# A change to a kernel

A Trainium2 kernel in Tile. Each change is traced through the code before it is run; then its result is given, and at the end why.

## The inputs

From the reference program:

~~~python
kernel_name = 'mk_adj_ffn_d2_adj_256_08e486'
~~~

The reference program's inputs, by name, type and shape:

~~~text
x: float32 [4096, 256]
adj: int32 [4096, 4096]
L0_gnn_W: float32 [4, 256, 64]
L0_gnn_a1: float32 [4, 64]
L0_gnn_a2: float32 [4, 64]
L0_ffn_ln_w: float32 [256]
L0_ffn_ln_b: float32 [256]
L0_ffn_W: float32 [256, 256]
L0_ffn_b: float32 [256]
L1_gnn_t: float32 []
L1_gnn_W1: float32 [4, 256, 64]
L1_gnn_a1: float32 [4, 128]
L1_gnn_W2: float32 [4, 256, 64]
L1_gnn_a2: float32 [4, 128]
L1_ffn_router_w1: float32 [256, 128]
L1_ffn_router_b1: float32 [128]
L1_ffn_router_w2: float32 [128, 6]
L1_ffn_router_b2: float32 [6]
L1_ffn_expert_w1: float32 [6, 256, 256]
L1_ffn_expert_b1: float32 [6, 256]
L1_ffn_expert_w2: float32 [6, 256, 256]
L1_ffn_expert_b2: float32 [6, 256]
L1_ffn_expert_w3: float32 [6, 256, 256]
L1_ffn_expert_b3: float32 [6, 256]
~~~

## The kernel

This version passes the check below. Parts that the changes do not touch are left out, as marked.

~~~python
import functools
import math
from contextlib import ExitStack
import concourse.bass as bass
import concourse.tile as tile
from concourse import mybir
from concourse.masks import make_identity
from concourse._compat import with_exitstack
F32 = mybir.dt.float32
BF16 = mybir.dt.bfloat16
F16 = mybir.dt.float16
I32 = mybir.dt.int32
I8 = mybir.dt.int8
F8 = mybir.dt.float8e4
AF = mybir.ActivationFunctionType
OP = mybir.AluOpType
AX = mybir.AxisListType
PSUM = bass.MemoryType.PSUM
DRAM = bass.MemoryType.DRAM
P = 128
C = 256
KC = C // P
H = 4
D = C // H
E = 6
G = 4
EPS = 1e-5
LEAK = 0.2
ONE8 = float(0x38)
FFN_STEPS = 30
DV = D + 1
SCALE = 2.0**-4
LOW = 2.0**11
TINY = 1e-30
def bcast_rows(ap, n=P):
    return bass.AP(tensor=ap.tensor, offset=ap.offset, ap=[[0, n]] + [list(x) for x in ap.ap])
@with_exitstack
def gnn_ffn_kernel(ctx: ExitStack, tc: tile.TileContext, a: dict, out: bass.AP):
    nc = tc.nc
    x, adj = a["x"], a["adj"]
    N = x.shape[0]
    NT = N // P
    NG = NT // G
    GR = G * P
    NJ = NT // 2
    TR = 2 * P
    NJC = NT // 8
    const = ctx.enter_context(tc.tile_pool(name="const", bufs=1))
    keep = ctx.enter_context(tc.tile_pool(name="keep", bufs=1))
    stream = ctx.enter_context(tc.tile_pool(name="stream", bufs=4))
    dram = ctx.enter_context(tc.tile_pool(name="dram", bufs=1, space=DRAM))
    ident = const.tile([P, P], F32, name="ident")
    make_identity(nc, ident)
    mone = const.tile([P, 1], F32, name="mone")
    nc.gpsimd.memset(mone, -1.0)
    ones = const.tile([2 * H, P], F32, name="ones")
    nc.gpsimd.memset(ones, 1.0)
    lnscale = const.tile([P, 1], F32, name="lnscale")
    nc.gpsimd.memset(lnscale, math.log(SCALE * LOW))
    mhalf = const.tile([P, G], F32, name="mhalf")
    nc.gpsimd.memset(mhalf, -0.5)
    edges = dram.tile([NJC, G, P, 4, 8, TR], F8, name="edges")
    fd = dram.tile([2 * H, N], F32, name="fd")
    x1d = dram.tile([N, C], F32, name="x1d")
    x2d = dram.tile([N, C], F32, name="x2d")
    h1d = dram.tile([N, C], F32, name="h1d")
    x3d = dram.tile([N, C], F32, name="x3d")
    def rows_of(t, g):
        return t[g * GR : (g + 1) * GR, :].rearrange("(r p) c -> p r c", p=P)
    ahead = {}
    def rows_in():
        return stream.tile([P, G * C], F32, name="rows")
    def load_ahead(src, g, view=rows_of):
        t = rows_in().rearrange("p (r c) -> p r c", c=C)
        nc.sync.dma_start(t, view(src, g))
        ahead[g] = t
    def over_std(pool, src):
        st = pool.tile([P, G, 6], F32, name="ln_st")
        mv = pool.tile([P, G, 2], F32, name="ln_mv")
        for r in range(G):
            nc.vector.bn_stats(st[:, r, :], src[:, r, :])
        for r in range(G):
            nc.vector.bn_aggr(mv[:, r, :], st[:, r, :])
        rstd = pool.tile([P, G], F32, name="ln_rstd")
        nc.vector.tensor_scalar(rstd, mv[:, :, 1], EPS, None, op0=OP.add)
        nc.gpsimd.tensor_tensor(rstd, rstd, mhalf, OP.pow)
        return rstd, mv
    def transposed(psum, src, name="tp"):
        ps = psum.tile([P, KC, GR], F32, name=name)
        for k in range(KC):
            for r in range(G):
                nc.tensor.transpose(ps[:, k, r * P : (r + 1) * P], src[:, r, k * P : (k + 1) * P], ident)
        return ps
    mean = const.tile([P, P], F32, name="mean")
    nc.gpsimd.memset(mean, 1.0 / C)
    def weights(tag, W, a_src, a_dst, norm):
        w = keep.tile([P, KC, C + 2 * H], F32, name=f"{tag}_w")
        def load(pool):
            for k in range(KC):
                nc.scalar.dma_start(
                    w[:, k, :C].rearrange("p (h o) -> p h o", h=H),
                    W[:, k * P : (k + 1) * P, :].rearrange("h p o -> p h o"),
                )
            ab = pool.tile([P, 2, H, D], F32, name=f"{tag}_ab")
            nc.scalar.dma_start(ab[:, 0], bcast_rows(a_src))
            nc.scalar.dma_start(ab[:, 1], bcast_rows(a_dst))
            return ab
        def make(pool, small_ps, ab):
            prod = pool.tile([P, 2, H, D], F32, name="prod")
            for k in range(KC):
                wk = w[:, k, :C].rearrange("p (h o) -> p h o", h=H)
                for s in range(2):
                    nc.vector.tensor_tensor(prod[:, s], wk, ab[:, s], OP.mult)
                nc.vector.tensor_reduce(
                    w[:, k, C:].rearrange("p (s h) -> p s h", s=2), prod, axis=AX.X, op=OP.add
                )
            if norm:
                pt = small_ps()[:, : C + 2 * H]
                for k in range(KC):
                    nc.tensor.matmul(pt, mean, w[:, k, :], start=(k == 0), stop=(k == KC - 1))
                for k in range(KC):
                    nc.vector.tensor_tensor(w[:, k, :], w[:, k, :], pt, OP.subtract)
        return w, (load, make)
    def attention(tag, src, norm, w, others, chunks, first, ends, following):
        starts = [sum(chunks[:c]) for c in range(len(chunks))]
        CM = max(chunks)
        with ExitStack() as scope:
            lay = scope.enter_context(tc.tile_pool(name=f"{tag}_lay", bufs=1))
            vals = lay.tile([P, NT, H, 2, 2, DV], F16, name="vals")
            r = lay.tile([P, NT, H], F32, name="r")
            nf2 = lay.tile([P, NT, H], F32, name="nf2")
            hs = lay.tile([P, 1, H, DV], F32, name="hs")
            mask = scope.enter_context(tc.tile_pool(name=f"{tag}_mask", bufs=4))
            fpool = scope.enter_context(tc.tile_pool(name=f"{tag}_f", bufs=2))
            end = None if first else scope.enter_context(tc.tile_pool(name=f"{tag}_end", bufs=1))
            masks, f1b = {}, {}
            pieces = scope.enter_context(tc.tile_pool(name=f"{tag}_pieces", bufs=2)) if first else None
            def load_f1(c, h):
                n0, w = starts[c] * P, chunks[c] * P
                f1b[c, h] = fpool.tile([P, CM * P], F32, name="f1b")
                nc.sync.dma_start(f1b[c, h][:, :w], bcast_rows(fd[h, n0 : n0 + w]))
            def load_mask(c, g):
                m = masks[c, g] = mask.tile([P, 4, 8, TR], F8, name="m")
                nc.sync.dma_start(m, edges[c, g])
            arow, prow = {}, {}
            def load_piece(c, n):
                g, part = n // 4, n % 4
                i0 = c * CM * P + part * TR
                arow[n] = pieces.tile([P, 2, 8 * P], I32, name="rows_a", bufs=3)
                nc.sync.dma_start(
                    arow[n],
                    adj[i0 : i0 + TR, g * 8 * P : (g + 1) * 8 * P].rearrange("(p s) n -> p s n", s=2),
                )
            def to_bytes(n):
                prow[n] = pieces.tile([P, 8 * P, 2], I8, name="rows_p", bufs=2)
                nc.vector.tensor_scalar(
                    prow[n].rearrange("p n s -> p s n"), arow.pop(n), 0, ONE8, op0=OP.is_gt, op1=OP.mult
                )
            def turn(dst, n):
                nc.sync.dma_start_transpose(
                    dst.rearrange("p j n -> p (j n)").bitcast(BF16).rearrange("p (j n) -> p j n", j=8),
                    prow.pop(n).rearrange("p n s -> p (n s)").bitcast(BF16),
                )
            def first_masks(n):
                g, part = n // 4, n % 4
                if part == 0:
                    masks[0, g] = mask.tile([P, 4, 8, TR], F8, name="m")
                to_bytes(n)
                turn(masks[0, g][:, part], n)
                if part == 3:
                    nc.sync.dma_start(edges[0, g], masks[0, g])
            with ExitStack() as ps:
                prep = ps.enter_context(tc.tile_pool(name=f"{tag}_prep", bufs=1))
                work = ps.enter_context(tc.tile_pool(name=f"{tag}_pw", bufs=2))
                ps_h = ps.enter_context(tc.tile_pool(name=f"{tag}_pph", bufs=1, space=PSUM))
                ps_s = ps.enter_context(tc.tile_pool(name=f"{tag}_pps", bufs=1, space=PSUM))
                ps_m = ps.enter_context(tc.tile_pool(name=f"{tag}_ppm", bufs=1, space=PSUM))
                sums = ps_m.tile([P, C], F32, name="sums") if norm else None
                ps_t = ps.enter_context(tc.tile_pool(name=f"{tag}_ppt", bufs=1, space=PSUM))
                xs = None if norm else prep.tile([P, KC, NG], F32, name="xs")
                fs = prep.tile([P, NT, 2 * H], F32, name="fs")
                mb = prep.tile([P, 1, H], F32, name="mb")
                rows, xTs, halves, stds = {}, {}, {}, {}
                def small_ps():
                    return ps_s.tile([P, 512], F32, name="sp")
                def load(g):
                    if g in ahead:
                        rows[g] = ahead.pop(g)
                    else:
                        load_ahead(src, g)
                        rows[g] = ahead.pop(g)
                def columns(g):
# ... lines 193 to 196 left out
                    xT = xTs[g] = work.tile([P, KC, GR], F32, name="xT")
                    if norm:
                        nc.scalar.copy(xT, pt)
                    else:
                        for k in range(KC):
                            nc.scalar.activation(
                                xT[:, k, :], pt[:, k, :], AF.Identity, accum_out=xs[:, k, g : g + 1]
                            )
                def greatest():
                    fm = prep.tile([P, 2 * H], F32, name="fm")
                    nc.vector.tensor_reduce(fm, fs[:, :G, :].rearrange("p t s -> p s t"), axis=AX.X, op=OP.max)
                    pt = small_ps()
                    nc.tensor.transpose(pt[: 2 * H, :P], fm, ident)
                    fx = prep.tile([2 * H, 1], F32, name="fx")
                    nc.vector.tensor_reduce(fx, pt[: 2 * H, :P], axis=AX.X, op=OP.max)
                    dm = prep.tile([2 * H, 2 * H], F32, name="dm")
                    nc.vector.tensor_scalar(dm, ident[: 2 * H, : 2 * H], fx, None, op0=OP.mult)
                    pt = small_ps()
                    nc.tensor.matmul(pt[:, : 2 * H], ones, dm, start=True, stop=True)
                    nc.vector.tensor_copy(mb[:, 0, :], pt[:, H : 2 * H])
                def products(g):
                    xT = xTs.pop(g)
                    phs = []
                    for i in range(G):
                        if i % 2 == 0:
                            phs.append(ps_h.tile([P, 2, 512], F32, name=f"ph{i // 2}"))
# ... lines 223 to 231 left out
                    hc = work.tile([P, G, C], F32, name="hc", bufs=1)
                    for i, ph in enumerate(phs):
                        t = g * G + 2 * i
                        f = ph[:, :, C : C + 2 * H]
                        if norm:
# ... lines 237 to 239 left out
                            )
                        else:
                            nc.vector.tensor_copy(fs[:, t : t + 2, :], f)
                        nc.scalar.copy(hc[:, 2 * i : 2 * i + 2, :], ph[:, :, :C])
                    if g == 0:
                        greatest()
                    gm = work.tile([P, G, H], F32, name="gm")
                    nc.vector.tensor_tensor(gm, fs[:, at, H:], mb.to_broadcast([P, G, H]), OP.subtract)
                    bd = work.tile([P, 2, G, H], F32, name="bd")
                    for part in range(2):
                        nc.scalar.activation(bd[:, part], gm, AF.Exp, bias=lnscale, scale=LEAK if part else 1.0)
                    pt = small_ps()
                    nc.tensor.transpose(
                        pt[: G * 2 * H, :P], fs[:, at, :].rearrange("p t s -> p (t s)"), ident
                    )
                    rows.pop(g)
                    if sums is not None:
                        for i in range(G):
                            nc.tensor.matmul(
                                sums,
                                stds[g][:, i : i + 1].to_broadcast([P, P]),
                                hc[:, i, :],
                                start=(g == 0 and i == 0),
                                stop=(g == NG - 1 and i == G - 1),
                            )
                    rt = work.tile([G * 2 * H, P], F32, name="rt")
# ... lines 266 to 268 left out
                    )
                    if (g + 1) * G == -(-chunks[0] // G) * G:
                        load_f1(0, 0)
                    b = bd
                    if norm:
                        b = work.tile([P, 2, G, H], F32, name="b")
                        nc.gpsimd.tensor_tensor(
                            b, bd, stds.pop(g)[:, None, :, None].to_broadcast([P, 2, G, H]), OP.mult
                        )
                    nc.gpsimd.tensor_scalar(nf2[:, at, :], fs[:, at, H:], -1.0, None, op0=OP.mult)
                    return hc, bd, b
                def upper(g, hc, bd, b):
                    at = slice(g * G, (g + 1) * G)
                    vs = []
                    for part in range(2):
                        v = halves[g, part] = work.tile([P, G, H, DV], F32, name="v", bufs=4)
                        nc.gpsimd.tensor_copy(v[:, :, :, D : D + 1], bd[:, part, :, :, None])
                        vs.append(v)
                    for part in range(2):
                        nc.vector.tensor_tensor(
                            vs[part][:, :, :, :D],
                            hc.rearrange("p i (h o) -> p i h o", h=H),
                            b[:, part, :, :, None].to_broadcast([P, G, H, D]),
                            OP.mult,
                        )
                    for part in range(2):
                        nc.scalar.activation(vals[:, at, :, part, 0, :], vs[part], AF.Copy, scale=1.0 / LOW)
                def lower(g):
                    at = slice(g * G, (g + 1) * G)
                    for part in range(2):
                        nc.vector.scalar_tensor_tensor(
                            vals[:, at, :, part, 1, :].rearrange("p t h c -> p (t h) c"),
                            vals[:, at, :, part, 0, :].rearrange("p t h c -> p (t h) c"),
                            -LOW,
                            halves.pop((g, part)).rearrange("p t h c -> p (t h) c"),
                            op0=OP.mult,
                            op1=OP.add,
                        )
                if first:
                    load_piece(0, 0)
                load(0)
                load(1)
                if first:
                    for n in (1, 2):
                        load_piece(0, n)
                if not first:
                    load_mask(0, 0)
                late = [functools.partial(make, prep, small_ps, get(prep)) for get, make in others]
                for g in range(NG + 2):
# ... lines 318 to 325 left out
                    if g < 2:
                        columns(g)
                    if g == 0 and late:
                        late.pop(0)()
                    if 1 <= g <= NG:
                        upper(g - 1, *now)
                    if first:
                        for n in range(2 * g, min(2 * g + 2, 16)):
                            first_masks(n)
                            if n + 3 < 16:
                                load_piece(0, n + 3)
                    elif g in (2, 4, 6):
                        load_mask(0, g // 2)
                    if g in (3, 5) and late:
                        late.pop(0)()
                nc.vector.tensor_tensor(r, fs[:, :, :H], mb.to_broadcast([P, NT, H]), OP.add)
                nc.scalar.activation(r, r, AF.Exp, scale=1.0 - LEAK)
                pt = sums
                if sums is None:
                    xt = prep.tile([P, KC], F32, name="xt")
                    nc.vector.tensor_reduce(xt, xs, axis=AX.X, op=OP.add)
                    xsb = prep.tile([P, KC, P], F32, name="xsb")
                    nc.gpsimd.tensor_copy(xsb, xt[:, :, None].to_broadcast([P, KC, P]))
                    pt = small_ps()
                    for k in range(KC):
                        nc.tensor.matmul(pt[:, :C], xsb[:, k, :], w[:, k, :C], start=(k == 0), stop=(k == KC - 1))
                nc.scalar.activation(
                    hs[:, 0, :, :D], pt[:, :C].rearrange("p (h o) -> p h o", h=H), AF.Copy, scale=TINY
                )
                nc.gpsimd.memset(hs[:, 0, :, D : D + 1], TINY * N)
            if first:
                end = scope.enter_context(tc.tile_pool(name=f"{tag}_end", bufs=1))
            work = scope.enter_context(tc.tile_pool(name=f"{tag}_work", bufs=2))
            ps_o = scope.enter_context(tc.tile_pool(name=f"{tag}_pso", bufs=1, space=PSUM))
            units = [(c, h, q) for c in range(len(chunks)) for h in range(H) for q in range(NJ)]
            steps, accs = {}, {}
            def step_of(at, s):
                if at >= len(units):
                    return
                c, h, q = units[at]
                if s == 0:
                    steps[at] = work.tile([P, 4, 2, TR], I8, name="st", bufs=4)
                out, f1, f2 = steps[at][:, :, s], f1b[c, h].rearrange("p (b n) -> p b n", n=TR), nf2[:, 2 * q + s, h : h + 1]
                if s == 1 and at % (6 if first and c + 1 < len(chunks) else 3) == 2:
                    nc.vector.tensor_scalar(out, f1, f2, -1.0, op0=OP.is_gt, op1=OP.mult)
                else:
                    nc.scalar.activation(out, f1, AF.Sign, bias=f2, scale=-1.0)
            def split(acc, n):
                return acc[:, :n, : 4 * DV].rearrange("p i (b s c) -> p i b s c", b=2, s=2)
            def lower_sums(i0, n, acc):
                lo = end.tile([P, 4, 2, DV], F32, name="lo", bufs=2)
                nc.scalar.activation(lo[:, :n], split(acc, n)[:, :, :, 1, :], AF.Copy, scale=1.0 / LOW)
                return lo
            def whole_sums(u, lo, i0, n, acc):
                nc.vector.tensor_tensor(
                    u[:, i0 : i0 + n], split(acc, n)[:, :, :, 0, :], lo[:, :n], OP.add
                )
            def close(c, h, u):
                nt, t0 = chunks[c], starts[c]
                begin, finish = ends
                more = begin(t0, nt, h, end)
                v = u[:, :, 0, :]
                nc.vector.tensor_tensor(
                    v[:, :nt], v[:, :nt], r[:, t0 : t0 + nt, h : h + 1].to_broadcast([P, nt, DV]), OP.mult
                )
                yield
                nc.vector.tensor_tensor(v[:, :nt], v[:, :nt], u[:, :nt, 1, :], OP.add)
                yield
                nc.vector.tensor_tensor(v[:, :nt], v[:, :nt], hs[:, :, h, :].to_broadcast([P, nt, DV]), OP.add)
                z = end.tile([P, CM, 1], F32, name="z", bufs=2)
                nc.vector.reciprocal(z[:, :nt], v[:, :nt, D : D + 1])
                yield
                o = v[:, :, :D]
                nc.vector.tensor_tensor(o[:, :nt], v[:, :nt, :D], z[:, :nt].to_broadcast([P, nt, D]), OP.mult)
                yield
                e = end.tile([P, CM, D], F32, name="e")
                nc.scalar.activation(e[:, :nt], o[:, :nt], AF.Exp)
                yield
                finish(t0, nt, h, o[:, :nt], e[:, :nt], more)
                yield
            todo = []
            def make(c):
                load_piece(c, 0)
                load_piece(c, 1)
                for n in range(16):
                    if n + 2 < 16:
                        load_piece(c, n + 2)
                    to_bytes(n)
                    yield
                    t = pieces.tile([P, 8, TR], F8, name="turned", bufs=3)
                    turn(t, n)
                    yield
                    yield
                    nc.sync.dma_start(edges[c, n // 4, :, n % 4], t)
                    yield
            LEAD, LAG = 2, 2
            pairs = {}
            def products(at, k):
                c, h, q = units[at]
                masked = pairs[at]
                for s in range(2):
                    j = 2 * q + s
                    v = vals[:, j, h].rearrange("p b s c -> p (b s c)")
                    i0, n, acc = accs[c, h][k]
                    for i in range(n):
                        at_i = (i0 + i) * P
                        rows = slice(at_i % TR, at_i % TR + P)
                        for part in range(2):
                            cols = slice(2 * part * DV, 2 * (part + 1) * DV)
                            nc.tensor.matmul(
                                acc[:, i, cols],
                                masked[part][:, at_i // TR, s, rows],
                                v[:, cols],
                                start=(j == 0 and part == 0),
                                stop=(j == NT - 1 and part == 1),
                                skip_group_check=True,
                            )
            def space(c, h, k):
                nt = chunks[c]
                n0 = 4 if nt > 6 else nt // 2
                i0, n = ((0, n0), (n0, nt - n0))[k]
                accs.setdefault((c, h), []).append(
                    (i0, n, ps_o.tile([P, (4, CM - 4)[k], 512], F32, name=f"acc{k}"))
                )
            closing, making = None, None
            with tc.manual_schedule(engines={mybir.EngineType.DVE, mybir.EngineType.Activation}):
                for at in range(LEAD):
                    for s in range(2):
                        step_of(at, s)
                for at in range(len(units) + LAG):
                    b = at - LAG
                    bc, bh, bq = units[b] if b >= 0 else (0, 0, -1)
                    before = units[b - 1][:2] if b > 0 and bq == 0 else None
                    if before:
                        u = end.tile([P, CM, 2, DV], F32, name="u")
                    if at < len(units):
                        c, h, q = units[at]
                        if q == 0 and h == 0 and first and c + 1 < len(chunks):
                            making = make(c + 1)
                        if q == 4 and at + NJ < len(units):
                            load_f1(*units[at + NJ - 4][:2])
                    los = []
                    for k in range(2):
                        if before:
                            los.append(lower_sums(*accs[before][k]))
                        step_of(at + LEAD, k)
                    if before:
                        whole_sums(u, los[0], *accs[before][0])
                    if at < len(units):
                        pairs[at] = [work.tile([P, 4, 2, TR], F8, name=f"m{part}", bufs=4) for part in range(2)]
                        whole, step, above, below = (
                            t.bitcast(I32).rearrange("p b s n -> p b (s n)")
                            for t in (
                                masks[c, q // 4][:, :, 2 * (q % 4) : 2 * (q % 4) + 2],
                                steps.pop(at),
                                *pairs[at],
                            )
                        )
                        nc.vector.tensor_tensor(above, step, whole, OP.bitwise_and)
                    if before:
                        whole_sums(u, los[1], *accs[before][1])
                        accs.pop(before)
                        closing = close(*before, u)
                    if at < len(units):
                        nc.vector.tensor_tensor(below, whole, above, OP.bitwise_xor)
                    if b >= 0:
                        for k in range(2):
                            if bq == 0:
                                space(bc, bh, k)
                            products(b, k)
                        pairs.pop(b)
                        if bh == H - 1 and bq % 4 == 3 and bc + 1 < len(chunks):
                            load_mask(bc + 1, bq // 4)
                        if bq in (1, 2, 3, 4, 6, 8) and closing is not None:
                            next(closing)
                    if making is not None:
                        next(making, None)
                    if at == len(units) - (8 if first else 4):
                        for g in range(3 if first else 2):
                            load_ahead(*following[:1], g, *following[1:])
            c, h, q = units[-1]
            u = end.tile([P, CM, 2, DV], F32, name="u")
            for k in range(2):
                whole_sums(u, lower_sums(*accs[c, h][k]), *accs[c, h][k])
            for _ in close(c, h, u):
                pass
    def to_rows(dst, src=None):
        def block(x, t, n, h):
            return x[t * P : (t + n) * P, h * D : (h + 1) * D].rearrange("(r p) d -> p r d", p=P)
        def begin(t, n, h, work):
            if src is not None:
                old = work.tile([P, 8, D], F32, name="old")
                nc.sync.dma_start(old[:, :n], block(src, t, n, h))
                return old[:, :n]
        def finish(t, n, h, u, e, old):
            if src is None:
                nc.vector.tensor_scalar(u, u, 0.0, -1.0, op0=OP.max, op1=OP.add)
            else:
                nc.vector.scalar_tensor_tensor(u, u, 0.0, old, op0=OP.max, op1=OP.add)
            nc.vector.scalar_tensor_tensor(e, e, 1.0, u, op0=OP.min, op1=OP.add)
            nc.sync.dma_start(block(dst, t, n, h), e)
# ... lines 527 to 529 left out
    for n in range(2):
        av = a[f"L1_gnn_a{n + 1}"]
        for got, to in zip(weights(f"g{n + 1}", a[f"L1_gnn_W{n + 1}"], av[:, :D], av[:, D:], not n), (gw, makers)):
            to.append(got)
    attention("g0", x, True, w0, [make, *makers], [8, 8, 8, 8], True, to_rows(x1d, x), [x1d])
    with ExitStack() as scope:
        one = scope.enter_context(tc.tile_pool(name="f_one", bufs=1))
        wT = one.tile([P, C], F32, name="wT")
        w16 = one.tile([P, 2, C], F16, name="w16")
        scale = one.tile([P, 2], F32, name="scale")
        under = one.tile([P, 2, G], F32, name="under")
        eps = one.tile([P, 2], F32, name="eps")
        nc.gpsimd.memset(eps[:, :1], EPS)
        nc.gpsimd.memset(eps[:, 1:], EPS * 1e-4)
        bias = one.tile([P, C], F32, name="bias")
        last = one.tile([P, C], F32, name="last")
        y = one.tile([P, NT, C], F32, name="y")
        work = scope.enter_context(tc.tile_pool(name="f_work", bufs=3))
        small = scope.enter_context(tc.tile_pool(name="f_small", bufs=6))
        x1 = {}
        def load(g):
            if g not in ahead:
                load_ahead(x1d, g)
            x1[g] = ahead.pop(g)
        measured, rates = {}, {}
        def measure(g):
            st = small.tile([P, G, 6], F32, name="x_st")
            mv = measured[g] = small.tile([P, G, 2], F32, name="x_mv")
            for r in range(G):
                nc.vector.bn_stats(st[:, r, :], x1[g][:, r, :])
            for r in range(G):
                nc.vector.bn_aggr(mv[:, r, :], st[:, r, :])
        def rate(g):
            mv = measured.pop(g)
            rs = small.tile([P, G], F32, name="x_rs")
            nc.scalar.activation(rs, mv[:, :, 1], AF.Identity, scale=1e-4, bias=eps[:, 1:])
            nc.gpsimd.tensor_tensor(rs, rs, mhalf, OP.pow)
            nm = small.tile([P, G], F32, name="x_nm")
            nc.gpsimd.tensor_tensor(nm, mv[:, :, 0], rs, OP.mult)
            nc.gpsimd.tensor_scalar(nm, nm, -1.0, None, op0=OP.mult)
            rates[g] = rs, nm
        def init(g):
            t = x1.pop(g)
            rs, nm = rates.pop(g)
            for r in range(G):
                nc.scalar.activation(
                    y[:, g * G + r, :], t[:, r, :], AF.Identity, scale=rs[:, r : r + 1], bias=nm[:, r : r + 1]
                )
        for g in range(4):
            load(g)
        with tc.tile_pool(name="f_prep", bufs=1) as prep, tc.tile_pool(name="f_pps", bufs=1, space=PSUM) as pps:
            ln = prep.tile([2 * KC, P], F32, name="ln")
            nc.scalar.dma_start(ln[:KC], a["L0_ffn_ln_w"].rearrange("(k p) -> k p", p=P))
            nc.scalar.dma_start(ln[KC:], a["L0_ffn_ln_b"].rearrange("(k p) -> k p", p=P))
            wr = prep.tile([P, KC, C], F32, name="wr")
# ... lines 585 to 591 left out
            ps = pps.tile([P, 2 * KC], F32, name="ps_ln")
            nc.tensor.transpose(ps, ln, ident[: 2 * KC, : 2 * KC])
            lnT = prep.tile([P, 2 * KC], F32, name="lnT")
            nc.vector.tensor_scalar(lnT, ps, 100.0, None, op0=OP.mult)
            lbb = prep.tile([P, KC, P], F32, name="lbb")
            nc.vector.tensor_copy(lbb, lnT[:, KC:, None].to_broadcast([P, KC, P]))
            ps = pps.tile([P, KC, C], F32, name="ps_w")
# ... lines 599 to 601 left out
            raw = prep.tile([P, KC, C], F32, name="raw")
            nc.vector.tensor_copy(raw, ps)
            ps = pps.tile([P, C], F32, name="ps_b")
# ... lines 605 to 610 left out
            ps = pps.tile([P, C], F32, name="ps_m")
# ... lines 612 to 615 left out
            sq = prep.tile([P, KC, C], F32, name="sq")
            nc.vector.tensor_tensor(sq, raw, raw, OP.mult)
            ps = pps.tile([P, C], F32, name="ps_m")
            for k in range(KC):
                nc.tensor.matmul(ps, mean, sq[:, k, :], start=(k == 0), stop=(k == KC - 1))
            far = prep.tile([P, 4], F32, name="far")
# ... lines 622 to 626 left out
            big = prep.tile([P, 2], F32, name="big")
# ... lines 628 to 633 left out
            bits = prep.tile([P, 2], I32, name="bits")
# ... lines 635 to 638 left out
            inv = prep.tile([P, 2], F32, name="inv")
# ... lines 640 to 651 left out
        ps_t = scope.enter_context(tc.tile_pool(name="f_pst", bufs=2, space=PSUM))
        ps_o = scope.enter_context(tc.tile_pool(name="f_pso", bufs=2, space=PSUM))
        th, zs, mvs, rs, zT, zT16, pos = {}, {}, {}, {}, {}, {}, {}
        units = FFN_STEPS * NG
        def slot(at):
            if 0 < at and at + 3 < NG:
                load(at + 3)
            g = at - (units - NG - 4)
            if 0 <= g < NG // 2:
                load(g)
            elif NG // 2 <= g < NG:
                x1[g] = work.tile([P, G, C], F32, name="x1", bufs=NG - NG // 2)
                nc.sync.dma_start(x1[g], rows_of(x1d, g))
            u = at - 3
            if 0 <= u < units:
                z = zs.pop(u)
                pt = ps_t.tile([P, GR], F32, name="tp")
                for r in range(G):
                    nc.tensor.transpose(pt[:, r * P : (r + 1) * P], z[:, r, :P], ident)
            u = at - 5
            if 0 <= u < units:
                g = u % NG
                po, rstd = pos.pop(u), rs.pop(u)
                end = u >= units - NG
                for r in range(G):
                    nc.vector.scalar_tensor_tensor(
                        y[:, g * G + r, :],
                        po[:, r, :],
                        rstd[:, r : r + 1],
                        last if end else bias,
                        op0=OP.mult,
                        op1=OP.add,
# ... lines 684 to 686 left out
            if 0 <= u < units:
                z = zs[u] = work.tile([P, G, C], F32, name="z")
                nc.scalar.activation(z, th.pop(u), AF.Silu, scale=0.01)
                z16 = work.tile([P, 2, G, P], F16, name="z16", bufs=4)
# ... lines 691 to 694 left out
                zT16[u] = work.tile([P, 2 * G, P], F16, name="zT16", bufs=4)
                nc.sync.dma_start_transpose(zT16[u], z16.rearrange("p s r c -> p (s r c)"))
            if at < units:
                g = at % NG
                th[at] = work.tile([P, G, C], F32, name="th", bufs=4)
                nc.scalar.activation(th[at], y[:, g * G : (g + 1) * G, :], AF.Tanh, scale=0.01)
                ins = nc.gpsimd.tensor_tensor(th[at], th[at], y[:, g * G : (g + 1) * G, :], OP.add)
                if lower is not None:
                    tc.add_manual_dep(
# ... lines 704 to 708 left out
            if 0 <= u < units:
                st = small.tile([P, G, 6], F32, name="z_st")
                mv = small.tile([P, G, 2], F32, name="z_mv")
                for r in range(G):
                    nc.vector.bn_stats(st[:, r, :], z[:, r, :])
                for r in range(G):
                    nc.vector.bn_aggr(mv[:, r, :], st[:, r, :])
                mvs[u] = mv
            u = at - 3
            if 0 <= u < units:
                zT[u] = work.tile([P, GR], F32, name="zT")
                nc.scalar.copy(zT[u], pt)
                rs[u] = small.tile([P, G], F32, name="z_rs")
                nc.scalar.activation(rs[u], mvs.pop(u)[:, :, 1], AF.Identity, bias=eps[:, :1])
                nc.gpsimd.tensor_tensor(rs[u], rs[u], mhalf, OP.pow)
                nc.gpsimd.tensor_tensor(rs[u], rs[u], under[:, int(u >= units - NG), :], OP.mult)
            if at + 2 < NG:
                rate(at + 2)
# ... lines 727 to 731 left out
            if 0 <= u < units:
                src, src16 = zT.pop(u), zT16.pop(u)
                po = pos[u] = ps_o.tile([P, G, C], F32, name="po")
                for r in range(G):
                    nc.tensor.matmul(po[:, r, :], src[:, r * P : (r + 1) * P], wT, start=True, stop=False)
                    for part in range(2):
                        for other in range(2):
                            nc.tensor.matmul(
                                po[:, r, :],
                                src16[:, part * G + r, :],
                                w16[:, other, :],
                                start=False,
                                stop=(part == 1 and other == 1),
                            )
            u = at - 5
            if units - NG <= u < units:
                g = u % NG
                t = x1.pop(g)
# ... lines 750 to 760 left out
        ):
            for at in range(units):
                slot(at)
        for at in range(units, units + 6):
            slot(at)
    RH = a["L1_ffn_router_w1"].shape[1]
# ... lines 767 to 772 left out
    NB = 1 + 2 * KC * E
# ... lines 774 to 776 left out
        at = 1 + i * KC * E
# ... lines 778 to 781 left out
    def runs_of(t, g):
        return t[g * GR : (g + 1) * GR, :].rearrange("(p r) c -> p r c", r=G)
    for n in range(2):
        attention(
            f"g{n + 1}",
            h1d if n else x2d,
            not n,
            gw[n],
            [],
            [8, 8, 8, 8],
            False,
            to_rows(x3d, x2d) if n else to_rows(h1d),
            [x3d, runs_of] if n else [h1d],
        )
    with ExitStack() as scope:
        T = 2 * N // TR + E - 1
        T2 = 2 * T
        one = scope.enter_context(tc.tile_pool(name="m_one", bufs=1))
        bT = one.tile([P, NB], F32, name="bT")
        acc = one.tile([P, NT, C], F32, name="acc")
        ws = one.tile([P, 2, NT], F32, name="ws")
        bsel = one.tile([P, T, 2 * KC], F32, name="bsel")
        expert = one.tile([P, T], I32, name="expert")
        dest = one.tile([P, T2], I32, name="dest")
        source = one.tile([P, T2], I32, name="source")
        ew = [one.tile([P, E, KC, C], F32, name=f"ew{i}") for i in range(3)]
        b3 = one.tile([P, E, C], F32, name="b3")
        nd = dram.tile([N, C], F32, name="nd")
        yd = dram.tile([2 * N + T * TR, C], F32, name="yd")
        with ExitStack() as rs:
            work = rs.enter_context(tc.tile_pool(name="r_work", bufs=2))
            rone = rs.enter_context(tc.tile_pool(name="r_one", bufs=1))
            psum = rs.enter_context(tc.tile_pool(name="r_ps", bufs=1, space=PSUM))
            ps_t = rs.enter_context(tc.tile_pool(name="r_pst", bufs=2, space=PSUM))
            def bank(name):
                return psum.tile([P, 512], F32, name=name)
# ... lines 818 to 820 left out
            lg = rone.tile([P, NT, E], F32, name="lg")
            rows, stds, fTs, rhs = {}, {}, {}, {}
            for g in range(NG + 2):
# ... lines 824 to 828 left out
                if 2 <= g:
# ... lines 830 to 833 left out
                    rh = rhs[g - 2] = work.tile([RH, GR], F32, name="rh")
                    nc.scalar.activation(rh, ps[:RH], AF.Relu, bias=bT[:RH, 0:1])
                if 1 <= g <= NG:
# ... lines 837 to 839 left out
                    nmr = work.tile([P, G], F32, name="nmr")
                    nc.vector.scalar_tensor_tensor(nmr, mv[:, :, 0], -1.0, rstd, op0=OP.mult, op1=OP.mult)
                    n = work.tile([P, G, C], F32, name="n")
# ... lines 843 to 847 left out
                    fT = fTs[u] = work.tile([P, KC, GR], F32, name="fT")
# ... lines 849 to 869 left out
            def numbers(name, pattern, base, step, dtype=F32):
                shape = [P] + [n for _, n in pattern]
                ti = rone.tile(shape, I32, name=f"{name}_i")
                nc.gpsimd.iota(ti, pattern=[list(x) for x in pattern], base=base, channel_multiplier=step)
                tf = rone.tile(shape, dtype, name=name)
                nc.gpsimd.tensor_copy(tf, ti)
                return tf
            HB = NT // 2
            along = numbers("along", [(1, max(T, N // TR))], 0, 0)
            along16 = numbers("along16", [(1, P), (0, HB)], 0, 0, F16)
            place = numbers("place", [(P, T2)], 2 * N + GR, 1)
            code = rone.tile([P, 2, NT, 2], F16, name="code")
# ... lines 882 to 886 left out
            before = rone.tile([P, P], F32, name="before")
# ... lines 888 to 891 left out
            before16 = rone.tile([P, P], BF16, name="before16")
            nc.gpsimd.tensor_copy(before16, before)
            all16 = rone.tile([P, P], BF16, name="all16")
            nc.gpsimd.memset(all16, 1.0)
            def over(t, n=NT, m=E):
                return t[:, :, None].to_broadcast([P, n, m])
            def best(src, name):
                t = rone.tile([P, NT], F32, name=name)
                nc.vector.tensor_reduce(t, src, axis=AX.X, op=OP.max)
                return t
            nc.vector.tensor_tensor(lg, lg, over(best(lg, "lmax")), OP.subtract)
            nc.scalar.activation(lg, lg, AF.Exp)
            tot = rone.tile([P, NT], F32, name="tot")
# ... lines 905 to 907 left out
            order = rone.tile([P, NT, E], F32, name="order")
            for e in range(E):
                nc.gpsimd.memset(order[:, :, e : e + 1], float(E - e))
            hot = rone.tile([P, 2, NT, E], F32, name="hot")
# ... lines 912 to 920 left out
            any_ = rone.tile([P, E, NT], BF16, name="any")
            nc.vector.tensor_tensor(any_.rearrange("p e t -> p t e"), hot[:, 0], hot[:, 1], OP.add)
            upto = rone.tile([P, E, NT], BF16, name="upto")
            below = rone.tile([P, E, NT], BF16, name="below")
            flat = [t.rearrange("p e t -> p (e t)") for t in (any_, upto, below)]
            nc.vector.tensor_tensor_scan(flat[1], flat[0], flat[0], 0.0, OP.add, OP.max)
            nc.vector.tensor_tensor(below, upto, any_, OP.subtract)
            psb, psw = bank("ps_s"), bank("ps_l")
            nc.tensor.matmul(psb[:, :E], all16, below[:, :, 0], start=True, stop=True)
            nc.tensor.matmul(psb[:, E : 2 * E], all16, upto[:, :, NT - 1], start=True, stop=True)
            nc.tensor.matmul(psw[:, : NT * E], before16, flat[0], start=True, stop=False)
            nc.tensor.matmul(psw[:, : NT * E], all16, flat[2], start=False, stop=True)
            ends = rone.tile([P, 2, E], F32, name="ends")
            nc.vector.tensor_copy(ends, psb[:, : 2 * E].rearrange("p (s e) -> p s e", s=2))
            count = rone.tile([P, E], F32, name="count")
            nc.vector.tensor_tensor(count, ends[:, 1], ends[:, 0], OP.subtract)
            many = rone.tile([P, E, N // TR], F32, name="many")
            nc.vector.scalar_tensor_tensor(
                many,
                along[:, None, : N // TR].to_broadcast([P, E, N // TR]),
                float(TR),
                count[:, :, None].to_broadcast([P, E, N // TR]),
                op0=OP.mult,
                op1=OP.is_lt,
            )
            tiles = rone.tile([P, E], F32, name="tiles")
            nc.vector.tensor_reduce(tiles, many, axis=AX.X, op=OP.add)
            first = rone.tile([P, E], F32, name="first")
            nc.vector.tensor_tensor_scan(first, tiles, tiles, 0.0, OP.add, OP.max)
            nc.vector.tensor_tensor(first, first, tiles, OP.subtract)
            shift = rone.tile([P, E], F32, name="shift")
            nc.vector.scalar_tensor_tensor(shift, first, float(TR), ends[:, 0], op0=OP.mult, op1=OP.subtract)
            at_ = rone.tile([P, E, NT], F32, name="at_")
            nc.vector.tensor_tensor(
                at_, psw[:, : NT * E].rearrange("p (e t) -> p e t", e=E), over(shift, E, NT), OP.add
            )
            mine = rone.tile([P, 2, NT, E], F32, name="mine")
            for i in range(2):
                nc.vector.tensor_tensor(mine[:, i], hot[:, i], at_.rearrange("p e t -> p t e"), OP.mult)
            pos = rone.tile([P, 2, NT], F32, name="pos")
            nc.vector.tensor_reduce(pos, mine, axis=AX.X, op=OP.add)
            posi = rone.tile([P, 2, NT], I32, name="posi")
            nc.vector.tensor_copy(posi, pos)
            nc.vector.tensor_scalar(posi, posi, 7, None, op0=OP.arith_shift_right)
            hi = rone.tile([P, 2, NT], F16, name="hi")
            nc.vector.tensor_copy(hi, posi)
            lo = rone.tile([P, 2, NT], F16, name="lo")
            nc.vector.scalar_tensor_tensor(lo, hi, -float(P), pos, op0=OP.mult, op1=OP.add)
            psi = bank("ps_r")
            for b in range(2 * NT // HB):
                i, t0 = b // 2, b % 2 * HB
                here = slice(t0, t0 + HB)
                ohl = work.tile([P, P, HB], F16, name="ohl")
# ... lines 974 to 976 left out
                ohh = work.tile([P, T2, HB], F32, name="ohh")
# ... lines 978 to 982 left out
                for t in range(HB):
                    nc.tensor.matmul(
                        psi[:, : 2 * T2],
                        ohl[:, :, t],
                        two[:, :, t, :],
                        start=(b == 0 and t == 0),
                        stop=(b == 2 * NT // HB - 1 and t == HB - 1),
                    )
            lst = rone.tile([P, T2, 2], F32, name="lst")
            nc.vector.tensor_copy(lst, psi[:, : 2 * T2].rearrange("p (n w) -> p n w", w=2))
            none = rone.tile([P, T2], F32, name="none")
            nc.vector.scalar_tensor_tensor(none, lst[:, :, 1], 0.0, place, op0=OP.is_equal, op1=OP.mult)
            df = rone.tile([P, T2], F32, name="df")
            nc.vector.scalar_tensor_tensor(df, lst[:, :, 1], float(GR), lst[:, :, 0], op0=OP.mult, op1=OP.add)
            nc.vector.scalar_tensor_tensor(df, df, -float(GR), none, op0=OP.add, op1=OP.add)
            sf = rone.tile([P, T2], F32, name="sf")
# ... lines 999 to 1002 left out
            seen = rone.tile([P, T, E - 1], F32, name="seen")
            nc.vector.tensor_tensor(
                seen,
                along[:, :T, None].to_broadcast([P, T, E - 1]),
                first[:, None, 1:].to_broadcast([P, T, E - 1]),
                OP.is_ge,
            )
            ex = rone.tile([P, T], F32, name="ex")
            nc.vector.tensor_reduce(ex, seen, axis=AX.X, op=OP.add)
            nc.vector.tensor_copy(expert, ex)
            ohe = rone.tile([P, T, E], F32, name="ohe")
# ... lines 1014 to 1016 left out
            sel = rone.tile([P, T, 2 * KC, E], F32, name="sel")
# ... lines 1018 to 1030 left out
        work = scope.enter_context(tc.tile_pool(name="m_work", bufs=3))
        ps_t = scope.enter_context(tc.tile_pool(name="m_pst", bufs=2, space=PSUM))
        ps_h = scope.enter_context(tc.tile_pool(name="m_psh", bufs=2, space=PSUM))
        ps_o = scope.enter_context(tc.tile_pool(name="m_pso", bufs=2, space=PSUM))
        rows, xT, hT, which, held = {}, {}, {}, {}, {}
        scatters = []
        def gather(i):
            rows[i] = work.tile([P, 2, C], F32, name="gx", bufs=4)
            for r in range(2):
                nc.gpsimd.indirect_dma_start(
                    out=rows[i][:, r, :],
                    out_offset=None,
                    in_=nd[:, :],
                    in_offset=bass.IndirectOffsetOnAxis(ap=source[:, 2 * i + r : 2 * i + r + 1], axis=0),
                )
        def turn(i):
            src = rows.pop(i)
            pt = ps_t.tile([P, KC, TR], F32, name="pt")
            for k in range(KC):
                for r in range(2):
                    nc.tensor.transpose(pt[:, k, r * P : (r + 1) * P], src[:, r, k * P : (k + 1) * P], ident)
            xT[i] = work.tile([P, KC, TR], F32, name="xT")
            nc.vector.tensor_copy(xT[i], pt)
        def fetch(i):
            which[i] = nc.values_load(
                expert[0:1, i : i + 1],
                engines=[mybir.EngineType.PE, mybir.EngineType.DVE, mybir.EngineType.Activation],
                min_val=0,
                max_val=E - 1,
                skip_runtime_bounds_check_because="a count of E - 1 comparisons",
            )
            held[i] = []
            for layer, copy in enumerate((nc.vector.tensor_copy, nc.scalar.copy)):
                held[i].append(work.tile([P, KC, C], F32, name=f"w{layer}"))
                copy(held[i][layer], ew[layer][:, bass.DynSlice(which[i], 1)].rearrange("p o k c -> p (o k) c"))
        def hidden(i, layer, src):
            ph = ps_h.tile([P, KC, TR], F32, name=f"ph{layer}")
# ... lines 1068 to 1077 left out
            hT[i] = work.tile([P, KC, TR], F32, name=f"h{layer}")
            for o in range(KC):
                b = bsel[:, i, layer * KC + o : layer * KC + o + 1]
                if layer == 0:
                    nc.scalar.activation(hT[i][:, o, :], ph[:, o, :], AF.Relu, bias=b)
                else:
                    nc.vector.tensor_scalar(hT[i][:, o, :], ph[:, o, :], b, 0.0, op0=OP.add, op1=OP.max)
        def result(i):
            src = hT.pop(i)
            po = ps_o.tile([P, 2, C], F32, name="po")
# ... lines 1088 to 1097 left out
            y = work.tile([P, 2, C], F32, name="ye")
# ... lines 1099 to 1132 left out
        def back(g, i):
            y = work.tile([P, G, C], F32, name="y", bufs=8)
            nc.sync.dma_start(y, runs_of(yd, i * NG + g))
            return y
# ... lines 1137 to 1148 left out
_INS = [
# ... lines 1150 to 1155 left out
def kernel(**inputs):
# ... lines 1157 to 1161 left out
    for name in _INS:
        v = _np.ascontiguousarray(inputs[name])
        arrays[f"in_{name}_dram"] = v
        args[name] = nc.dram_tensor(
            f"in_{name}_dram", v.shape, mybir.dt.from_np(v.dtype), kind="ExternalInput"
        ).ap()
    out = nc.dram_tensor("out_0_dram", arrays["in_x_dram"].shape, F32, kind="ExternalOutput").ap()
# ... lines 1169 to 1173 left out
~~~

## The check

Each version is built for the chip and then run in the instruction-level simulator with its race detector on. The run must end, and the outputs must be finite and agree with the reference within bounds. A version can fail by a data race, a semaphore race, a deadlock, NaN or inf, wrong values, a read of memory that it has not written, or a refusal by the build. The simulator fills memory that was never written with NaN and refuses most reads of bytes that still belong to an earlier tile. Tile gives a tile its slot at its first write; tiles of one tag take their slots in the order in which the code first writes them, while other ready work may be reordered; a deadlock over slots is found when the kernel is built.

## Change 1, to the kernel above

~~~diff
--- before.py
+++ after.py
@@ -42,7 +42,8 @@
     NT = N // P
     NG = NT // G
     GR = G * P
-    NJ = NT // 2
+    JU = 4
+    NJ = NT // JU
     TR = 2 * P
     NJC = NT // 8
     const = ctx.enter_context(tc.tile_pool(name="const", bufs=1))
@@ -364,9 +365,11 @@
                     return
                 c, h, q = units[at]
                 if s == 0:
-                    steps[at] = work.tile([P, 4, 2, TR], I8, name="st", bufs=4)
-                out, f1, f2 = steps[at][:, :, s], f1b[c, h].rearrange("p (b n) -> p b n", n=TR), nf2[:, 2 * q + s, h : h + 1]
-                if s == 1 and at % (6 if first and c + 1 < len(chunks) else 3) == 2:
+                    steps[at] = work.tile([P, 4, JU, TR], I8, name="st", bufs=4)
+                out = steps[at][:, :, s]
+                f1 = f1b[c, h].rearrange("p (b n) -> p b n", n=TR)
+                f2 = nf2[:, JU * q + s, h : h + 1]
+                if s == JU - 1 and at % 5 < (2 if first and c + 1 < len(chunks) else 4):
                     nc.vector.tensor_scalar(out, f1, f2, -1.0, op0=OP.is_gt, op1=OP.mult)
                 else:
                     nc.scalar.activation(out, f1, AF.Sign, bias=f2, scale=-1.0)
@@ -415,16 +418,14 @@
                     t = pieces.tile([P, 8, TR], F8, name="turned", bufs=3)
                     turn(t, n)
                     yield
-                    yield
                     nc.sync.dma_start(edges[c, n // 4, :, n % 4], t)
-                    yield
-            LEAD, LAG = 2, 2
+            LEAD, LAG = 1, 1
             pairs = {}
             def products(at, k):
                 c, h, q = units[at]
                 masked = pairs[at]
-                for s in range(2):
-                    j = 2 * q + s
+                for s in range(JU):
+                    j = JU * q + s
                     v = vals[:, j, h].rearrange("p b s c -> p (b s c)")
                     i0, n, acc = accs[c, h][k]
                     for i in range(n):
@@ -450,7 +451,7 @@
             closing, making = None, None
             with tc.manual_schedule(engines={mybir.EngineType.DVE, mybir.EngineType.Activation}):
                 for at in range(LEAD):
-                    for s in range(2):
+                    for s in range(JU):
                         step_of(at, s)
                 for at in range(len(units) + LAG):
                     b = at - LAG
@@ -462,26 +463,23 @@
                         c, h, q = units[at]
                         if q == 0 and h == 0 and first and c + 1 < len(chunks):
                             making = make(c + 1)
-                        if q == 4 and at + NJ < len(units):
-                            load_f1(*units[at + NJ - 4][:2])
+                        if q == 2 and at + NJ < len(units):
+                            load_f1(*units[at + NJ - 2][:2])
                     los = []
                     for k in range(2):
                         if before:
                             los.append(lower_sums(*accs[before][k]))
-                        step_of(at + LEAD, k)
+                        for s in range(JU // 2):
+                            step_of(at + LEAD, k * JU // 2 + s)
                     if before:
                         whole_sums(u, los[0], *accs[before][0])
                     if at < len(units):
-                        pairs[at] = [work.tile([P, 4, 2, TR], F8, name=f"m{part}", bufs=4) for part in range(2)]
-                        whole, step, above, below = (
+                        pairs[at] = [steps.pop(at).bitcast(F8), work.tile([P, 4, JU, TR], F8, name="below", bufs=3)]
+                        whole, above, below = (
                             t.bitcast(I32).rearrange("p b s n -> p b (s n)")
-                            for t in (
-                                masks[c, q // 4][:, :, 2 * (q % 4) : 2 * (q % 4) + 2],
-                                steps.pop(at),
-                                *pairs[at],
-                            )
+                            for t in (masks[c, q * JU // 8][:, :, JU * q % 8 : JU * q % 8 + JU], *pairs[at])
                         )
-                        nc.vector.tensor_tensor(above, step, whole, OP.bitwise_and)
+                        nc.vector.tensor_tensor(above, above, whole, OP.bitwise_and)
                     if before:
                         whole_sums(u, los[1], *accs[before][1])
                         accs.pop(before)
@@ -494,13 +492,13 @@
                                 space(bc, bh, k)
                             products(b, k)
                         pairs.pop(b)
-                        if bh == H - 1 and bq % 4 == 3 and bc + 1 < len(chunks):
-                            load_mask(bc + 1, bq // 4)
-                        if bq in (1, 2, 3, 4, 6, 8) and closing is not None:
+                        if bh == H - 1 and bq % 2 == 1 and bc + 1 < len(chunks):
+                            load_mask(bc + 1, bq // 2)
+                        if 0 < bq < 7 and closing is not None:
                             next(closing)
                     if making is not None:
                         next(making, None)
-                    if at == len(units) - (8 if first else 4):
+                    if at == len(units) - (4 if first else 2):
                         for g in range(3 if first else 2):
                             load_ahead(*following[:1], g, *following[1:])
             c, h, q = units[-1]
~~~

### Trace

1. The hunks, in the diff's order.
 - `JU = 4`, `NJ = NT // JU`. `chunks` sums to 32, so NT = 32 and NJ goes from 16 to 8. There are 4·4·8 = 128 units, 32 per chunk.
 - `step_of`: `st` becomes [P, 4, 4, 256] I8 with bufs=4, and the DVE share changes.
 - `make`: two of the four `yield`s per piece go. `LEAD, LAG = 1, 1`.
 - `products`: four source tiles per unit, `j = JU * q + s`.
 - The lead-in and the trip loop: four steps per unit, `load_f1` at q == 2, tags `m0`/`m1` replaced by `st` used in place plus `below` (4096 bytes, bufs=3).
 - `load_mask` at odd bq, `next(closing)` at bq 1 to 6, `load_ahead` at 124 (first) or 126.

2. Space in the first attention's main phase, bytes per partition.
 - const: ident, ones, mean 512 each, three small tiles at 32: 1632. keep: three weights of 2112: 6336. stream: 16384.
 - lay: vals 66560, r 512, nf2 512, hs 1056: 68640. mask 32768. f 8192.
 - pieces: rows_a 24576, rows_p 4096, turned 6144: 34816.
 - end: old 2048, u 4160, lo 4160, z 64, e 2048: 12480. work: 16384 + 12288 = 28672.
 - The sum is 209920. The Trainium skill's SBUF page gives 224 KiB less 16 KiB of descriptor scratch, about 208 KiB. The printed tiles fit by about 2,900. The later attentions have no pieces pool.

3. Mask slices. `JU * q % 8` groups as (4q) % 8, so q = 0 gives 0:4 of group 0, q = 3 gives 4:8 of group 1, q = 7 gives 4:8 of group 3. With s added, this is source tile j = 4q + s at j // 8 and j % 8, which agrees with `nf2[:, JU * q + s, h : h + 1]`. Both `bitcast` results keep 4096 bytes, and 256 bytes become 64 words, so the `(s n)` merge is contiguous.

4. Is the AND in place legal? `nc.vector.tensor_tensor(above, above, whole, OP.bitwise_and)` writes each word where it read it, all in SBUF. The skill's vector page gives `tensor_tensor` no 2×_2P mode, so no second port writes ahead of a read at another place. A step byte of -1 keeps 0x38; 1 or 0 gives 0. The XOR then yields the complement, as its values require.

5. Slots and waits. Trip `at` writes st for at+1, forms the pair for at, and multiplies b = at-1. Trip 0 has no products; trip 128 has only products(127). A middle trip 50 writes st(51) into the slot of st(47), whose products came in trip 48. below(50) takes the slot of below(47), also finished in trip 48. DVE and ACT follow written order, and every awaited product stands in an earlier trip. No cycle arises.

6. Accumulators. For bq == 0 at trip 9, `before` is unit 7's head, whose products ran in trip 8. `lower_sums` and both `whole_sums` precede `space` and the new matmuls. acc0 and acc1 take four banks each, and `i` has its own bank. j runs 0..31 over q and s, so start falls once at j == 0, part 0, and part 1 finds its bits clear. This holds.

7. f1b: at = 2 loads units[8], first used by step_of(8) in trip 7. at = 114 loads units[120], the last head. The two slots hold only current and next heads. `close` has six yields, and bq 1..6 gives six `next`s.

8. Does `make` still end within a chunk? Its remaining yields per piece are one after `to_bytes(n)` and one after `turn(t, n)`. The store `nc.sync.dma_start(edges[c, n // 4, :, n % 4], t)` follows the second yield. Call 1 converts piece 0; call 2 turns it; call 3 stores it and converts piece 1. In general, call 2n+1 converts n, call 2n+2 turns n, and call 2n+3 stores n. Piece 7 is stored in call 17. Piece 15 is converted in call 31, turned in call 32 and stored in call 33.

9. Calls available: `next(making, None)` runs once per trip. `making = make(c + 1)` is set at q == 0, h == 0, thus at = 0, 32 and 64. The generator for chunk 1 receives calls in trips 0 to 31, which is 32. At trip 32 the top of the trip puts `make(2)` in its place before any call. The store of piece 15 into edges[1, 3, :, 3] is therefore never issued. Chunk 2 loses edges[2, 3, :, 3] the same way at trip 64. In the earlier version, four yields times 16 pieces made 64 calls for 64 trips, with the store before the last yield.

10. Who reads it? `load_mask(bc + 1, bq // 2)` with bh == 3 and bq == 7 occurs at b = 31, trip 32, and reads all of edges[1, 3], `nc.sync.dma_start(m, edges[c, g])`. Parts 0 to 2 were stored in calls 27, 29 and 31; part 3 has no writer. `first_masks` writes only edges[0, g]. For chunk 3, the generator survives into trip 96, but its call 33 comes after `load_mask(3, 3)` in that trip, so that load also precedes its store.

11. The other groups of chunk 1: group 0 is loaded in trip 26, its last store being call 9 in trip 8; group 2 in trip 30, its last store being call 25 in trip 24. Those have writers. The mask slot of (1, g) follows the last AND and XOR of (0, g), so no slot fault adds to this.

12. `load_ahead` at trip 124 reads x1d tiles 0 to 11, in chunks 0 and 1, closed long before. The left-out part of the first `products` concerns the prep phase and does not bear on step 9.

13. Weighing: the missing store is certain on every schedule, since it is fixed while the Python loop traces. The first such read is the mask load of chunk 1, group 3, from DRAM never written. If that load were let through, the NaN fill in the mask bytes would reach the AND, the matmuls and x1d; the read itself comes first. The forecast is a read of unwritten memory, with NaN as the next most likely report.

Verdict before the run: it reads memory that it has not written, or goes out of bounds (chance of passing: 3 in 100).

### Result

The version produced NaN or inf.

~~~text
NonfiniteError: edges_79 has 262144 nan elements, 25%
~~~

## Trying a fix

Steps 9 and 10 found it: `edges_79` is `edges`, and 262144 = 128·8·256 is the one piece edges[1, 3, :, 3], 25% of the load of edges[1, 3]. The deleted yields set it off. The store of piece 15 needs a place within 32 calls.

~~~diff
--- before.py
+++ after.py
@@ -418,6 +418,6 @@
                     t = pieces.tile([P, 8, TR], F8, name="turned", bufs=3)
                     turn(t, n)
+                    nc.sync.dma_start(edges[c, n // 4, :, n % 4], t)
                     yield
-                    nc.sync.dma_start(edges[c, n // 4, :, n % 4], t)
             LEAD, LAG = 1, 1
             pairs = {}
~~~

Call 2n+2 now turns and stores piece n, so piece 15 is stored in call 32, at trips 31, 63 and 95, each one trip before its group is loaded. Slot counts and space stay the same. The store waits for the transpose just ahead of it on the sync queue; neither needs anything queued behind it, so no deadlock is expected. A fault hidden by the early NaN stop remains possible. Chance of passing: 88 in 100.

The patched version passed the check.

The run confirms that the patch cures the fault; the patched version was not run on a chip. "The deleted yields set it off" is false: each deleted yield saved calls, and `NJ = NT // JU` left 32 trips where the earlier version had 64. The patch gives up the trip between a transpose and its store on the sync queue, and leaves no call spare. Later chunks share `make`, so no other place needs mending.

## Why change 1 failed

The rule comes from the code: a generator's calls must cover its stores, and each store has to be traced before the load that reads it. Before the change, four yields per piece met 64 trips per chunk, and piece 15 was stored in call 64, just in time. Halving the trips left 32 calls per chunk, one short of call 33, in which change 1 would have stored piece 15. A chip would be harmed too, since no instruction writes those mask bytes in time.

The trace in hindsight. The forecast was right in substance and rests on steps 8 to 10. Step 13 put NaN as the next most likely report after a read of unwritten memory; these are one event, reported as NaN in the bytes of `edges`. No second fault showed once the store was in time. The passing run also settles that the build accepts the space of step 2 and the in-place AND of step 4, both of which the patched version keeps.

To carry over. When a change alters the trips that drive a generator or the yields in it, count the call in which each store is issued against the calls made before the generator is replaced or that store's data is loaded, whichever comes first.
